# A change to a kernel

A Trainium2 kernel in Tile. Each change is traced through the code before it is run; then its result is given, and at the end why.

## The inputs

From the reference program:

~~~python
kernel_name = 'mk_seq_preln_d1_jaxref_r4_4589a2'
~~~

The reference program's inputs, by name, type and shape:

~~~text
L0_attn_hidden_states: float32 [4, 512, 512]
L0_attn_Wq: float32 [512, 1024]
L0_attn_Wk: float32 [512, 1024]
L0_attn_Wv: float32 [512, 2048]
L0_attn_Wg: float32 [512, 2048]
L0_attn_Ws: float32 [512, 1024]
L0_attn_Wo: float32 [2048, 512]
L0_attn_g_norm_weight: float32 [128]
L0_ffn_gate_w: float32 [512, 1536]
L0_ffn_up_w: float32 [512, 1536]
L0_ffn_down_w: float32 [1536, 512]
L0_ffn_gate_scale: float32 [1536]
L0_ffn_up_scale: float32 [1536]
L0_ffn_down_scale: float32 [512]
~~~

## The kernel

This version passes the check below.

~~~python
from contextlib import ExitStack
import concourse.bass as bass
import concourse.tile as tile
from concourse import mybir
from concourse._compat import with_exitstack
from concourse.masks import make_identity
F32 = mybir.dt.float32
F32R = mybir.dt.float32r
I32 = mybir.dt.int32
AF = mybir.ActivationFunctionType
ALU = mybir.AluOpType
AX = mybir.AxisListType
P = 128
EPS = 1e-5
@with_exitstack
def kernel_body(
    ctx: ExitStack,
    tc: tile.TileContext,
    x: bass.AP,
    Wq: bass.AP,
    Wk: bass.AP,
    Wv: bass.AP,
    Wg: bass.AP,
    Ws: bass.AP,
    Wo: bass.AP,
    g_norm: bass.AP,
    gate_w: bass.AP,
    up_w: bass.AP,
    down_w: bass.AP,
    gate_scale: bass.AP,
    up_scale: bass.AP,
    down_scale: bass.AP,
    out: bass.AP,
):
    nc = tc.nc
    B, T, D = x.shape
    DK = M = 64
    DV = 128
    H = Wq.shape[1] // DK
    FF = gate_w.shape[1]
    NT = T // P
    KC = D // P
    HG = 2
    NG = H // HG
    HM = HG * M
    HV = HG * DV
    NFC = FF // P
    QSCALE = DK ** -0.5
    const = ctx.enter_context(tc.tile_pool(name="const", bufs=1))
    resid = ctx.enter_context(tc.tile_pool(name="resid", bufs=1))
    wpool = ctx.enter_context(tc.tile_pool(name="wpool", bufs=2))
    one = ctx.enter_context(tc.tile_pool(name="one", bufs=1))
    two = ctx.enter_context(tc.tile_pool(name="two", bufs=2))
    dram = ctx.enter_context(tc.tile_pool(name="dram", bufs=1, space=bass.MemoryType.DRAM))
    ps = ctx.enter_context(tc.tile_pool(name="ps", bufs=2, space=bass.MemoryType.PSUM))
    ps1 = ctx.enter_context(tc.tile_pool(name="ps1", bufs=1, space=bass.MemoryType.PSUM))
    x1 = [resid.tile([P, NT, D], F32, tag=f"x1_{b}", name=f"x1_{b}") for b in range(B)]
    def load_x(b, split):
        src = x[b].rearrange("(n p) d -> p n d", p=P)
        if split:
            for n in range(NT):
                (nc.scalar if n % 2 else nc.sync).dma_start(x1[b][:, n, :], src[:, n, :])
        else:
            nc.sync.dma_start(x1[b], src)
    WCOLS = 3 * KC * HM + 2 * KC * HV + HG * D
    def cut(w, start, chunks, width):
        return w[:, start : start + chunks * width].rearrange("p (c n) -> p c n", c=chunks)
    def load_attn_weights(g):
        w = wpool.tile([P, WCOLS], F32, tag="w", name=f"wa_{g}")
        v, at = {}, 0
        for nm, src, width in (("s", Ws, HM), ("k", Wk, HM), ("q", Wq, HM), ("v", Wv, HV), ("g", Wg, HV)):
            v[nm] = cut(w, at, KC, width)
            at += KC * width
            nc.sync.dma_start(
                v[nm], src[:, g * width : (g + 1) * width].rearrange("(c p) n -> p c n", p=P)
            )
        v["o"] = cut(w, at, HG, D)
        nc.sync.dma_start(v["o"], Wo[g * HV : (g + 1) * HV, :].rearrange("(c p) n -> p c n", p=P))
        return v
    rounded = [
        dram.tile([P, 3, D], F32, tag=f"rounded_{c}", name=f"rounded_{c}") for c in range(NFC)
    ]
    CH = 3
    HOMES = (
        [("st", "kT", "qT"), ("e", "kn", "okT"), ("eT", "ok", "rzT")],
        [("v", "wT"), ("sg", "a0"), ("og", "a1")],
    )
    fw = {}
    def load_ffn_buffer(c0):
        w = wpool.tile([P, CH, 3, D], F32R, tag="w", name=f"wf_{c0}")
        for k in range(CH):
            nc.sync.dma_start(w[:, k].bitcast(F32), rounded[c0 + k])
            fw[c0 + k] = tuple(w[:, k, m, :] for m in range(3))
    def load_ffn_homes(c0, homes):
        for c, tags in enumerate(homes, c0):
            parts = []
            for tag in tags:
                n = 2 if len(tags) == 2 and not parts else 1
                m = len(parts)
                w = one.tile([P, n, D], F32R, tag=tag, name=f"wf_{c}_{m}")
                nc.sync.dma_start(w.bitcast(F32), rounded[c][:, m : m + n, :])
                parts += [w[:, i, :] for i in range(n)]
            fw[c] = tuple(parts)
    aw = {}
    load_x(0, True)
    aw[0] = load_attn_weights(0)
    for b in range(1, B):
        load_x(b, False)
    aw[1] = load_attn_weights(1)
    ident = const.tile([P, P], F32, tag="ident", name="ident")
    make_identity(nc, ident)
    tri = const.tile([P, P], F32, tag="tri", name="tri")
    nc.gpsimd.memset(tri, 1.0)
    nc.gpsimd.affine_select(
        out=tri,
        in_=tri,
        compare_op=ALU.is_ge,
        fill=0.0,
        base=0,
        pattern=[[1, P]],
        channel_multiplier=-1,
    )
    mhalf = const.tile([P, NT * HG], F32, tag="mhalf", name="mhalf")
    nc.gpsimd.memset(mhalf, -0.5)
    dsc = const.tile([P, D], F32, tag="dsc", name="dsc")
    NS = 2 * NFC + 1
    srow = const.tile([NS, P], F32, tag="srow", name="srow")
    scol = const.tile([P, NS], F32, tag="scol", name="scol")
    gwh = const.tile([P, 1], F32, tag="gwh", name="gwh")
    def load_scales():
        nc.gpsimd.dma_start(dsc, down_scale.partition_broadcast(P))
        nc.gpsimd.dma_start(srow[0:NFC, :], gate_scale.rearrange("(c p) -> c p", p=P))
        nc.gpsimd.dma_start(srow[NFC : 2 * NFC, :], up_scale.rearrange("(c p) -> c p", p=P))
        nc.gpsimd.dma_start(srow[2 * NFC : NS, :], g_norm.rearrange("(c p) -> c p", p=P))
    def scale_columns():
        pt = ps.tile([P, 512], F32, tag="tr", name="ps_scol")
        nc.tensor.transpose(pt[:, :NS], srow, ident[:NS, :NS])
        nc.vector.tensor_copy(scol, pt[:, :NS])
        nc.vector.tensor_scalar_mul(gwh, scol[:, 2 * NFC : NS], 0.5)
    xnT = [None] * B
    xlo = [None] * B
    def layernorm_T(b, which):
        src = x1[b]
        split = which == 2
        dst = resid.tile([P, KC, T], F32R if split else F32, tag=f"xnT_{b}", name=f"xnT{which}_{b}")
        low = resid.tile([P, KC, T], F32R, tag=f"xlo_{b}", name=f"xlo_{b}") if split else None
        stats = two.tile([P, NT, 6], F32, tag="stats", name=f"stats{which}_{b}")
        mv = two.tile([P, NT, 2], F32, tag="mv", name=f"mv{which}_{b}")
        rstd = two.tile([P, NT], F32, tag="rstd", name=f"rstd{which}_{b}")
        parts = [slice(n, n + 1) for n in range(NT)] if (b, which) == (0, 1) else [slice(0, NT)]
        def measure(part):
            for n in range(NT)[part]:
                nc.vector.bn_stats(stats[:, n, :], src[:, n, :])
                nc.vector.bn_aggr(mv[:, n, :], stats[:, n, :])
            nc.vector.tensor_scalar_add(rstd[:, part], mv[:, part, 1], EPS)
            nc.gpsimd.tensor_tensor(rstd[:, part], rstd[:, part], mhalf[:, part], ALU.pow)
        xn = {}
        def normalise(n):
            if n < len(parts):
                measure(parts[n])
            if 0 < n <= NT:
                n -= 1
                xn[n] = two.tile([P, D], F32, tag="xn", name=f"xn{which}_{b}_{n}")
                nc.vector.tensor_scalar(
                    xn[n], src[:, n, :], mv[:, n, 0:1], rstd[:, n : n + 1], ALU.subtract, ALU.mult
                )
        def step(n):
            pt = ps.tile([P, KC, P], F32, tag="tr", name=f"ps_xn{which}_{b}_{n}")
            for c in range(KC):
                nc.tensor.transpose(pt[:, c, :], xn[n][:, c * P : (c + 1) * P], ident)
            normalise(n + 3)
            cols = slice(n * P, (n + 1) * P)
            nc.scalar.copy(dst[:, :, cols], pt)
            if split:
                nc.vector.tensor_tensor(
                    low[:, :, cols], pt, dst[:, :, cols].bitcast(F32), ALU.subtract
                )
        for n in range(3):
            normalise(n)
        xnT[b], xlo[b] = dst, low
        return [lambda n=n: step(n) for n in range(NT)]
    steps = []
    def next_step():
        if steps:
            steps.pop(0)()
    def project_T(w, b, col0, name):
        pp = ps.tile([P, T], F32, tag="proj", name=name)
        for c in range(KC):
            nc.tensor.matmul(
                pp, w[:, c, col0 : col0 + P], xnT[b][:, c, :], start=(c == 0), stop=(c == KC - 1)
            )
        return pp
    def project_block(pp, w, b, half, r):
        n = 2 * half + r
        for c in range(KC):
            nc.tensor.matmul(
                pp[:, r, :],
                xnT[b][:, c, n * P : (n + 1) * P],
                w[:, c, :],
                start=(c == 0),
                stop=(c == KC - 1),
            )
    def transpose_4(src, name):
        pt = ps.tile([P, NT, P], F32, tag="tr", name=name)
        for n in range(NT):
            s = src[:, n, :] if len(src.shape) == 3 else src[:, n * P : (n + 1) * P]
            nc.tensor.transpose(pt[:, n, :], s, ident)
        return pt
    def diagonal_blocks(lT, rT, name):
        pa = [ps.tile([P, NT, P], F32, tag="att", name=f"ps_{name}_{h}") for h in range(HG)]
        for n in range(NT):
            cols = slice(n * P, (n + 1) * P)
            for h in range(HG):
                rows = slice(h * M, (h + 1) * M)
                nc.tensor.matmul(pa[h][:, n, :], lT[rows, cols], rT[rows, cols], start=True, stop=True)
        blocks = []
        for h in range(HG):
            a = one.tile([P, NT, P], F32, tag=f"a{h}", name=f"{name}_{h}")
            nc.vector.tensor_tensor(a, pa[h], tri.unsqueeze(1).to_broadcast([P, NT, P]), ALU.mult)
            blocks.append(a)
        return blocks
    def add_up(state, pt):
        nc.vector.tensor_copy(state[:, 0, :], pt[:, 0, :])
        for n in range(1, NT - 1):
            nc.vector.tensor_tensor(state[:, n, :], pt[:, n, :], state[:, n - 1, :], ALU.add)
    def states(left, right, width, name):
        pt = ps.tile([P, NT - 1, width], F32, tag="tr", name=name)
        for n in range(NT - 1):
            for h in range(HG):
                nc.tensor.matmul(
                    pt[h * M : (h + 1) * M, n, :],
                    left[:, n, h * M : (h + 1) * M],
                    right[:, n, h * width : (h + 1) * width],
                    start=True,
                    stop=True,
                )
        return pt
    NH = NT * HG
    LAST = f"{NG - 1}_{B - 1}"
    def attention_unit(g, b, before, beside):
        u = f"{g}_{b}"
        w = aw[g]
        pp = project_T(w["s"], b, 0, f"ps_s_{u}")
        st = one.tile([P, T], F32, tag="st", name=f"st_{u}")
        nc.vector.tensor_scalar(st, pp, 32.0, -32.0, ALU.min, ALU.max)
        eT = one.tile([P, T], F32, tag="eT", name=f"eT_{u}")
        nc.scalar.activation(eT, st, AF.Exp)
        pp = project_T(w["k"], b, 0, f"ps_k_{u}")
        kT = one.tile([P, T], F32, tag="kT", name=f"kT_{u}")
        nc.scalar.copy(kT, pp)
        rzT = one.tile([P, T], F32, tag="rzT", name=f"rzT_{u}")
        nc.vector.tensor_tensor_scan(rzT, eT, eT, 0.0, ALU.add, ALU.max)
        nc.vector.reciprocal(rzT, rzT)
        pp = project_T(w["q"], b, 0, f"ps_q_{u}")
        qT = one.tile([P, T], F32, tag="qT", name=f"qT_{u}")
        nc.scalar.mul(qT, pp, QSCALE)
        pt = transpose_4(eT, f"ps_e_{u}")
        e = one.tile([P, NT, HM], F32, tag="e", name=f"e_{u}")
        nc.vector.tensor_copy(e, pt)
        pt = transpose_4(kT, f"ps_kn_{u}")
        kn = one.tile([P, NT, HM], F32, tag="kn", name=f"kn_{u}")
        nc.scalar.copy(kn, pt)
        v = one.tile([P, NT, HV], F32, tag="v", name=f"v_{u}")
        pp = ps.tile([P, 2, HV], F32, tag="proj", name=f"ps_v_{u}_0")
        project_block(pp, w["v"], b, 0, 0)
        project_block(pp, w["v"], b, 0, 1)
        nc.scalar.copy(v[:, 0:2, :], pp)
        pt = states(kn, e, M, f"ps_sk_{u}")
        sk = one.tile([P, NT - 1, M], F32, tag="sk", name=f"sk_{u}")
        for work in beside:
            work()
        add_up(sk, pt)
        a = diagonal_blocks(kT, qT, f"a_{u}")
        pp = ps.tile([P, 2, HV], F32, tag="proj", name=f"ps_v_{u}_1")
        project_block(pp, w["v"], b, 1, 0)
        project_block(pp, w["v"], b, 1, 1)
        nc.scalar.copy(v[:, 2:4, :], pp)
        next_step()
        if before is not None:
            oT = one.tile([P, HG, T], F32, tag="oT", name=f"oT_{u}")
            transpose_output(oT, *before, 0)
        pok = ps1.tile([P, T], F32, tag="acc", name=f"ps_ok_{u}")
        for n in range(1, NT):
            cols = slice(n * P, (n + 1) * P)
            for h in range(HG):
                rows = slice(h * M, (h + 1) * M)
                nc.tensor.matmul(
                    pok[rows, cols], sk[rows, n - 1, :], qT[rows, cols], start=(n == 1), stop=False
                )
        for n in range(NT):
            for h in range(HG):
                rows = slice(h * M, (h + 1) * M)
                nc.tensor.matmul(
                    pok[rows, n * P : (n + 1) * P],
                    e[:, n, rows],
                    a[h][:, n, :],
                    start=False,
                    stop=(n == NT - 1),
                )
        okT = one.tile([P, T], F32, tag="okT", name=f"okT_{u}")
        nc.vector.tensor_tensor(okT, pok, rzT, ALU.mult)
        psv = states(e, v, DV, f"ps_sv_{u}")
        sv = one.tile([P, NT - 1, DV], F32, tag="sv", name=f"sv_{u}")
        add_up(sv, psv)
        next_step()
        sg = one.tile([P, NT, HV], F32, tag="sg", name=f"sg_{u}")
        def gate(half, pp):
            th = two.tile([P, 2, HV], F32, tag="ez", name=f"th_{u}_{half}")
            nc.scalar.activation(th, pp, AF.Tanh, scale=0.5)
            nc.vector.scalar_tensor_tensor(
                sg[:, 2 * half : 2 * half + 2, :], th, 1.0, pp, ALU.add, ALU.mult
            )
        pg = [ps.tile([P, 2, HV], F32, tag="proj", name=f"ps_g_{u}_{half}") for half in range(2)]
        project_block(pg[0], w["g"], b, 0, 0)
        pt = transpose_4(okT, f"ps_okn_{u}").rearrange("p n (h m) -> p (n h) m", m=M)
        mx = two.tile([P, NH], F32, tag="mx", name=f"mx_{u}")
        nc.vector.tensor_reduce(mx, pt, AX.X, ALU.max)
        ok = one.tile([P, NH, M], F32, tag="ok", name=f"ok_{u}")
        nc.vector.tensor_tensor(ok, pt, mx.unsqueeze(2).to_broadcast([P, NH, M]), ALU.subtract)
        nc.scalar.activation(ok, ok, AF.Exp)
        sm = two.tile([P, NH], F32, tag="sm", name=f"sm_{u}")
        nc.vector.tensor_reduce(sm, ok, AX.X, ALU.add)
        nc.vector.scalar_tensor_tensor(sm, sm, EPS, sm, ALU.mult, ALU.mult)
        project_block(pg[0], w["g"], b, 0, 1)
        gate(0, pg[0])
        if before is not None:
            transpose_output(oT, *before, 1)
        project_block(pg[1], w["g"], b, 1, 0)
        pt = transpose_4(ok.rearrange("p (n h) m -> p n (h m)", h=HG), f"ps_w_{u}")
        wT = one.tile([P, T], F32, tag="wT", name=f"wT_{u}")
        nc.vector.tensor_tensor(wT, pt.rearrange("p n t -> p (n t)"), rzT, ALU.mult)
        project_block(pg[1], w["g"], b, 1, 1)
        gate(1, pg[1])
        bb = diagonal_blocks(eT, wT, f"b_{u}")
        next_step()
        if before is not None:
            project_output(before[0], before[1], oT)
        else:
            next_step()
        po = ps1.tile([P, HG, NT, DV], F32, tag="acc", name=f"ps_ov_{u}")
        for n in range(1, NT):
            for h in range(HG):
                rows = slice(h * M, (h + 1) * M)
                nc.tensor.matmul(
                    po[:, h, n, :],
                    wT[rows, n * P : (n + 1) * P],
                    sv[rows, n - 1, :],
                    start=(n == 1),
                    stop=False,
                )
        for h in range(HG):
            for n in range(NT):
                nc.tensor.matmul(
                    po[:, h, n, :],
                    bb[h][:, n, :],
                    v[:, n, h * DV : (h + 1) * DV],
                    start=False,
                    stop=(n == NT - 1),
                )
        og = one.tile([P, HG, NT, DV], F32, tag="og", name=f"og_{u}")
        for h in range(HG):
            nc.scalar.activation(og[:, h], po[:, h], AF.Square)
        rs = two.tile([P, HG, NT], F32, tag="rs", name=f"rs_{u}")
        nc.vector.tensor_reduce(rs, og, AX.X, ALU.add)
        nc.vector.scalar_tensor_tensor(
            rs, rs, 1.0 / DV, sm.rearrange("p (n h) -> p h n", h=HG), ALU.mult, ALU.add
        )
        nc.gpsimd.tensor_tensor(rs, rs, mhalf.rearrange("p (h n) -> p h n", h=HG), ALU.pow)
        nc.vector.tensor_tensor(og, po, rs.unsqueeze(3).to_broadcast([P, HG, NT, DV]), ALU.mult)
        nc.gpsimd.tensor_tensor(og, og, sg.rearrange("p n (h v) -> p h n v", h=HG), ALU.mult)
        return g, b, og
    def transpose_output(oT, g, b, og, h):
        pt = transpose_4(og[:, h], f"ps_oT_{g}_{b}_{h}")
        nc.scalar.activation(oT[:, h, :], pt.rearrange("p n t -> p (n t)"), AF.Copy, scale=gwh)
    def project_output(g, b, oT):
        u = f"{g}_{b}"
        for n in range(NT):
            pp = ps.tile([P, D], F32, tag="proj", name=f"ps_o_{u}_{n}")
            for h in range(HG):
                nc.tensor.matmul(
                    pp,
                    oT[:, h, n * P : (n + 1) * P],
                    aw[g]["o"][:, h, :],
                    start=(h == 0),
                    stop=(h == HG - 1),
                )
            nc.vector.tensor_tensor(x1[b][:, n, :], x1[b][:, n, :], pp, ALU.add)
            if n == 1 and u != LAST:
                next_step()
        if b == B - 1:
            if g + 2 < NG:
                aw[g + 2] = load_attn_weights(g + 2)
            else:
                load_ffn_buffer((g + 2 - NG) * 2 * CH)
    QMAX = 464.0
    BIG = 3.0e38
    to_round = [(c, m) for c in range(NFC) for m in range(3)]
    staged = []
    def stage():
        if to_round:
            c, m = to_round.pop(0)
            cols = slice(c * P, (c + 1) * P)
            w = two.tile([P, D], F32, tag="qw", name=f"qw_{c}_{m}")
            if m < 2:
                src = (gate_w, up_w)[m][:, cols].rearrange("(c p) n -> p c n", p=P)
                nc.sync.dma_start(w.rearrange("p (c n) -> p c n", n=P), src)
            else:
                nc.sync.dma_start(w, down_w[cols, :])
            staged.append((c, m, w))
    def quantize():
        if not staged:
            return
        c, m, w = staged.pop(0)
        stage()
        a = one.tile([P, D], F32, tag="qa", name=f"qa_{c}_{m}")
        t = one.tile([P, D], F32, tag="qt", name=f"qt_{c}_{m}")
        nc.vector.tensor_scalar(t.bitcast(I32), w.bitcast(I32), 0x7FFFFFFF, None, ALU.bitwise_and)
        nc.vector.tensor_scalar(a.bitcast(I32), w.bitcast(I32), 0x7F800000, None, ALU.bitwise_and)
        nc.vector.tensor_scalar(t, t, QMAX, BIG, ALU.is_gt, ALU.mult)
        nc.vector.scalar_tensor_tensor(a, a, 2.0 ** -6, t, ALU.max, ALU.max)
        nc.vector.scalar_tensor_tensor(t, a, 1.5 * 2.0 ** 20, w, ALU.mult, ALU.add)
        q = one.tile([P, D], F32, tag="qq", name=f"qq_{c}_{m}")
        nc.vector.scalar_tensor_tensor(q, a, -1.5 * 2.0 ** 20, t, ALU.mult, ALU.add)
        nc.sync.dma_start(rounded[c][:, m, :], q)
    def project_split(w, b, name):
        pp = ps.tile([P, T], F32, tag="proj", name=name)
        for c in range(KC):
            for x in (xnT[b], xlo[b]):
                nc.tensor.matmul(
                    pp,
                    w[:, c * P : (c + 1) * P],
                    x[:, c, :],
                    start=(c == 0 and x is xnT[b]),
                    stop=(c == KC - 1 and x is xlo[b]),
                )
        return pp
    def ffn_hidden(b, c):
        u = f"{b}_{c}"
        gs = scol[:, c : c + 1]
        us = scol[:, NFC + c : NFC + c + 1]
        pg = project_split(fw[c][0], b, f"ps_fg_{u}")
        act = two.tile([P, T], F32, tag="ez", name=f"act_{u}")
        nc.scalar.activation(act, pg, AF.Silu, scale=gs)
        pu = project_split(fw[c][1], b, f"ps_fu_{u}")
        h = two.tile([P, T], F32, tag="h", name=f"h_{u}")
        nc.vector.scalar_tensor_tensor(h, pu, us, act, ALU.mult, ALU.mult)
        hi = two.tile([P, T], F32R, tag="qw", name=f"hi_{u}")
        nc.scalar.copy(hi, h)
        lo = one.tile([P, T], F32R, tag=("qa", "qt")[c % 2], name=f"lo_{u}")
        nc.vector.tensor_tensor(lo, h, hi.bitcast(F32), ALU.subtract)
        return hi, lo
    def ffn_down(b, c, parts, sums):
        def end(n):
            y = two.tile([P, D], F32, tag="xn", name=f"y_{b}_{n}")
            nc.vector.tensor_tensor(y, sums[n], dsc, ALU.mult)
            add = nc.vector if b == B - 1 and n % 2 else nc.gpsimd
            add.tensor_tensor(x1[b][:, n, :], x1[b][:, n, :], y, ALU.add)
            nc.sync.dma_start(out[b, n * P : (n + 1) * P, :], x1[b][:, n, :])
        for n in (2, 3, 0, 1):
            for k in range(2):
                nc.tensor.matmul(
                    sums[n],
                    parts[k][:, n * P : (n + 1) * P],
                    fw[c][2],
                    start=(c == 0 and k == 0),
                    stop=(c == NFC - 1 and k == 1),
                )
            if c == NFC - 1 and n > 1:
                end(n)
        if c == NFC - 1:
            for n in range(2):
                end(n)
    EVERY = {
        mybir.EngineType.PE,
        mybir.EngineType.DVE,
        mybir.EngineType.Activation,
        mybir.EngineType.Pool,
        mybir.EngineType.SP,
    }
    with tc.manual_schedule(engines=EVERY):
        for step in layernorm_T(0, 1):
            step()
        before = None
        for g in range(NG):
            for b in range(B):
                beside = []
                if g == 0 and b + 1 < B:
                    beside = [lambda: steps.extend(layernorm_T(b + 1, 1))]
                    if b == 0:
                        beside.append(load_scales)
                elif g == NG - 1 and b >= 2:
                    beside = [lambda: steps.extend(layernorm_T(b - 2, 2))]
                elif 0 < g < NG - 1:
                    beside = [quantize] * (2 if b % 2 else 1)
                if (g, b) == (0, B - 1):
                    beside = [stage]
                before = attention_unit(g, b, before, beside)
                if before[:2] == (0, 0):
                    scale_columns()
        assert not to_round and not staged
        prev = None
        for b in range(B):
            for c in range(NFC):
                h = ffn_hidden(b, c)
                if (b, c) == (0, 0):
                    load_ffn_homes(CH, HOMES[0])
                if (b, c) == (0, 1):
                    steps += layernorm_T(B - 2, 2)
                    oT = one.tile([P, HG, T], F32, tag="oT", name="oT_last")
                    for head in range(HG):
                        transpose_output(oT, *before, head)
                if (b, c) == (0, 2):
                    project_output(before[0], before[1], oT)
                    load_ffn_homes(3 * CH, HOMES[1])
                if (b, c) == (0, 6):
                    steps += layernorm_T(B - 1, 2)
                if prev is not None:
                    pb, pc, parts = prev
                    if pc == 0:
                        acc = ps1.tile([P, 2, D], F32, tag="acc", name=f"ps_fd_{pb}")
                        sums = [acc[:, n, :] for n in range(2)]
                        sums += [
                            ps.tile([P, D], F32, tag="att", name=f"ps_fe_{pb}_{n}") for n in range(2)
                        ]
                    ffn_down(pb, pc, parts, sums)
                if b == 0 and c > 1:
                    next_step()
                prev = (b, c, h)
        ffn_down(*prev, sums)
_INS = [
    "L0_attn_hidden_states",
    "L0_attn_Wq",
    "L0_attn_Wk",
    "L0_attn_Wv",
    "L0_attn_Wg",
    "L0_attn_Ws",
    "L0_attn_Wo",
    "L0_attn_g_norm_weight",
    "L0_ffn_gate_w",
    "L0_ffn_up_w",
    "L0_ffn_down_w",
    "L0_ffn_gate_scale",
    "L0_ffn_up_scale",
    "L0_ffn_down_scale",
]
_OUTS = [((4, 512, 512), "float32")]
def kernel(**inputs):
    import numpy as _np
    import concourse.bacc as _bacc
    import concourse.tile as _tile
    from concourse import mybir as _mybir
    from concourse.bass_utils import run_bass_kernel_spmd as _run
    nc = _bacc.Bacc("TRN2", target_bir_lowering=False, num_devices=1)
    arrays, args = {}, []
    for name in _INS:
        a = _np.ascontiguousarray(inputs[name])
        arrays[f"in_{name}_dram"] = a
        args.append(nc.dram_tensor(f"in_{name}_dram", a.shape, _mybir.dt.from_np(a.dtype), kind="ExternalInput").ap())
    for i, (shape, dtype) in enumerate(_OUTS):
        dt = _mybir.dt.from_np(_np.dtype(dtype))
        args.append(nc.dram_tensor(f"out_{i}_dram", shape, dt, kind="ExternalOutput").ap())
    with _tile.TileContext(nc) as tc:
        kernel_body(tc, *args)
    r = _run(nc, [arrays], core_ids=[0])
    got = tuple(r.results[0][f"out_{i}_dram"] for i in range(len(_OUTS)))
    return got[0]
~~~

## The check

Each version is built for the chip and then run in the instruction-level simulator with its race detector on. The run must end, and the outputs must be finite and agree with the reference within bounds. A version can fail by a data race, a semaphore race, a deadlock, NaN or inf, wrong values, a read of memory that it has not written, or a refusal by the build. The simulator fills memory that was never written with NaN and refuses most reads of bytes that still belong to an earlier tile. Tile gives a tile its slot at its first write; tiles of one tag take their slots in the order in which the code first writes them, while other ready work may be reordered; a deadlock over slots is found when the kernel is built.

## Change 1, to the kernel above

~~~diff
--- before.py
+++ after.py
@@ -83,7 +83,7 @@
     CH = 3
     HOMES = (
         [("st", "kT", "qT"), ("e", "kn", "okT"), ("eT", "ok", "rzT")],
-        [("v", "wT"), ("sg", "a0"), ("og", "a1")],
+        [("v", "wT"), ("oT", "a0"), ("og", "a1")],
     )
     fw = {}
     def load_ffn_buffer(c0):
@@ -183,9 +183,10 @@
     def next_step():
         if steps:
             steps.pop(0)()
-    def project_T(w, b, col0, name):
-        pp = ps.tile([P, T], F32, tag="proj", name=name)
-        for c in range(KC):
+    def project_T(w, b, col0, name, pp=None, chunks=None):
+        if pp is None:
+            pp = ps.tile([P, T], F32, tag="proj", name=name)
+        for c in chunks or range(KC):
             nc.tensor.matmul(
                 pp, w[:, c, col0 : col0 + P], xnT[b][:, c, :], start=(c == 0), stop=(c == KC - 1)
             )
@@ -303,15 +304,12 @@
         sv = one.tile([P, NT - 1, DV], F32, tag="sv", name=f"sv_{u}")
         add_up(sv, psv)
         next_step()
-        sg = one.tile([P, NT, HV], F32, tag="sg", name=f"sg_{u}")
-        def gate(half, pp):
-            th = two.tile([P, 2, HV], F32, tag="ez", name=f"th_{u}_{half}")
+        sg = [one.tile([P, T], F32, tag=f"sg{h}", name=f"sg_{u}_{h}") for h in range(HG)]
+        def gate(h, pp):
+            th = two.tile([P, T], F32, tag="ez", name=f"th_{u}_{h}")
             nc.scalar.activation(th, pp, AF.Tanh, scale=0.5)
-            nc.vector.scalar_tensor_tensor(
-                sg[:, 2 * half : 2 * half + 2, :], th, 1.0, pp, ALU.add, ALU.mult
-            )
-        pg = [ps.tile([P, 2, HV], F32, tag="proj", name=f"ps_g_{u}_{half}") for half in range(2)]
-        project_block(pg[0], w["g"], b, 0, 0)
+            nc.vector.scalar_tensor_tensor(sg[h], th, 1.0, pp, ALU.add, ALU.mult)
+        pg = project_T(w["g"], b, 0, f"ps_g_{u}_0", None, (0, 1))
         pt = transpose_4(okT, f"ps_okn_{u}").rearrange("p n (h m) -> p (n h) m", m=M)
         mx = two.tile([P, NH], F32, tag="mx", name=f"mx_{u}")
         nc.vector.tensor_reduce(mx, pt, AX.X, ALU.max)
@@ -321,16 +319,16 @@
         sm = two.tile([P, NH], F32, tag="sm", name=f"sm_{u}")
         nc.vector.tensor_reduce(sm, ok, AX.X, ALU.add)
         nc.vector.scalar_tensor_tensor(sm, sm, EPS, sm, ALU.mult, ALU.mult)
-        project_block(pg[0], w["g"], b, 0, 1)
-        gate(0, pg[0])
+        project_T(w["g"], b, 0, None, pg, (2, 3))
+        gate(0, pg)
         if before is not None:
             transpose_output(oT, *before, 1)
-        project_block(pg[1], w["g"], b, 1, 0)
+        pg = project_T(w["g"], b, DV, f"ps_g_{u}_1", None, (0, 1))
         pt = transpose_4(ok.rearrange("p (n h) m -> p n (h m)", h=HG), f"ps_w_{u}")
         wT = one.tile([P, T], F32, tag="wT", name=f"wT_{u}")
         nc.vector.tensor_tensor(wT, pt.rearrange("p n t -> p (n t)"), rzT, ALU.mult)
-        project_block(pg[1], w["g"], b, 1, 1)
-        gate(1, pg[1])
+        project_T(w["g"], b, DV, None, pg, (2, 3))
+        gate(1, pg)
         bb = diagonal_blocks(eT, wT, f"b_{u}")
         next_step()
         if before is not None:
@@ -367,11 +365,12 @@
         )
         nc.gpsimd.tensor_tensor(rs, rs, mhalf.rearrange("p (h n) -> p h n", h=HG), ALU.pow)
         nc.vector.tensor_tensor(og, po, rs.unsqueeze(3).to_broadcast([P, HG, NT, DV]), ALU.mult)
-        nc.gpsimd.tensor_tensor(og, og, sg.rearrange("p n (h v) -> p h n v", h=HG), ALU.mult)
-        return g, b, og
-    def transpose_output(oT, g, b, og, h):
+        return g, b, og, sg
+    def transpose_output(oT, g, b, og, sg, h):
         pt = transpose_4(og[:, h], f"ps_oT_{g}_{b}_{h}")
-        nc.scalar.activation(oT[:, h, :], pt.rearrange("p n t -> p (n t)"), AF.Copy, scale=gwh)
+        nc.vector.scalar_tensor_tensor(
+            oT[:, h, :], pt.rearrange("p n t -> p (n t)"), gwh, sg[h], ALU.mult, ALU.mult
+        )
     def project_output(g, b, oT):
         u = f"{g}_{b}"
         for n in range(NT):
@@ -434,6 +433,7 @@
                     stop=(c == KC - 1 and x is xlo[b]),
                 )
         return pp
+    KEPT = 3
     def ffn_hidden(b, c):
         u = f"{b}_{c}"
         gs = scol[:, c : c + 1]
@@ -444,30 +444,36 @@
         pu = project_split(fw[c][1], b, f"ps_fu_{u}")
         h = two.tile([P, T], F32, tag="h", name=f"h_{u}")
         nc.vector.scalar_tensor_tensor(h, pu, us, act, ALU.mult, ALU.mult)
-        hi = two.tile([P, T], F32R, tag="qw", name=f"hi_{u}")
+        if b == B - 1 and c >= NFC - KEPT:
+            both = resid.tile([P, 2, T], F32R, tag=f"xlo_{c - NFC + KEPT}", name=f"both_{u}")
+            hi, lo = both[:, 0, :], both[:, 1, :]
+        else:
+            hi = two.tile([P, T], F32R, tag="qw", name=f"hi_{u}")
+            lo = one.tile([P, T], F32R, tag=("qa", "qt")[c % 2], name=f"lo_{u}")
         nc.scalar.copy(hi, h)
-        lo = one.tile([P, T], F32R, tag=("qa", "qt")[c % 2], name=f"lo_{u}")
         nc.vector.tensor_tensor(lo, h, hi.bitcast(F32), ALU.subtract)
         return hi, lo
-    def ffn_down(b, c, parts, sums):
+    def ffn_down(b, chunks, sums):
         def end(n):
             y = two.tile([P, D], F32, tag="xn", name=f"y_{b}_{n}")
             nc.vector.tensor_tensor(y, sums[n], dsc, ALU.mult)
-            add = nc.vector if b == B - 1 and n % 2 else nc.gpsimd
+            add = nc.vector if b == B - 1 else nc.gpsimd
             add.tensor_tensor(x1[b][:, n, :], x1[b][:, n, :], y, ALU.add)
             nc.sync.dma_start(out[b, n * P : (n + 1) * P, :], x1[b][:, n, :])
+        last = chunks[-1][0] == NFC - 1
         for n in (2, 3, 0, 1):
-            for k in range(2):
-                nc.tensor.matmul(
-                    sums[n],
-                    parts[k][:, n * P : (n + 1) * P],
-                    fw[c][2],
-                    start=(c == 0 and k == 0),
-                    stop=(c == NFC - 1 and k == 1),
-                )
-            if c == NFC - 1 and n > 1:
+            for c, parts in chunks:
+                for k in range(2):
+                    nc.tensor.matmul(
+                        sums[n],
+                        parts[k][:, n * P : (n + 1) * P],
+                        fw[c][2],
+                        start=(c == 0 and k == 0),
+                        stop=(c == NFC - 1 and k == 1),
+                    )
+            if last and n > 1:
                 end(n)
-        if c == NFC - 1:
+        if last:
             for n in range(2):
                 end(n)
     EVERY = {
@@ -498,7 +504,7 @@
                 if before[:2] == (0, 0):
                     scale_columns()
         assert not to_round and not staged
-        prev = None
+        prev, kept = None, []
         for b in range(B):
             for c in range(NFC):
                 h = ffn_hidden(b, c)
@@ -512,7 +518,7 @@
                 if (b, c) == (0, 2):
                     project_output(before[0], before[1], oT)
                     load_ffn_homes(3 * CH, HOMES[1])
-                if (b, c) == (0, 6):
+                if (b, c) == (1, 0):
                     steps += layernorm_T(B - 1, 2)
                 if prev is not None:
                     pb, pc, parts = prev
@@ -522,11 +528,14 @@
                         sums += [
                             ps.tile([P, D], F32, tag="att", name=f"ps_fe_{pb}_{n}") for n in range(2)
                         ]
-                    ffn_down(pb, pc, parts, sums)
-                if b == 0 and c > 1:
+                    if pb == B - 1 and pc >= NFC - KEPT:
+                        kept.append((pc, parts))
+                    else:
+                        ffn_down(pb, [(pc, parts)], sums)
+                if c > 1:
                     next_step()
                 prev = (b, c, h)
-        ffn_down(*prev, sums)
+        ffn_down(B - 1, kept + [(c, h)], sums)
 _INS = [
     "L0_attn_hidden_states",
     "L0_attn_Wq",
~~~

### Trace

1. The hunks in order.
 - `HOMES`: the FFN home pair ("sg","a0") becomes ("oT","a0"), pool `one`.
 - `project_T`: takes an existing `pp` and a subset of chunks; tag "proj".
 - Gate: `sg` becomes two [P,T] tiles under "sg0"/"sg1", holding the gate transposed; the projections are split (0,1) and (2,3).
 - The GpSimd multiply by `sg` goes; `transpose_output` multiplies on VectorE with `gwh` and `sg[h]`.
 - `ffn_hidden`: for b=3, c≥9, `hi`/`lo` live in a [P,2,T] tile under "xlo_0..2".
 - `ffn_down`: takes a list of chunks, loops n outside chunks; the last batch's adds all go to VectorE.
 - Driver: `kept`; `layernorm_T(B - 1, 2)` moves from (0,6) to (1,0); `next_step` runs for every b.

2. Sizes. B=4, T=D=512, so NT=KC=4. The loads at c0 = 0, 3, 6, 9 with CH=3 give NFC=12. The rounding work is 36 pieces at 6 per middle g, hence 6 middle groups and NG=8. This agrees with `assert not to_round`.

3. Is the split gate projection a sound accumulation group? Chunks (0,1) give start at c=0, and (2,3) give stop at c=3, into the same `pp`. Between the halves only "tr" tiles are written by the PE, in other PSUM tiles, so no `start` clears this bank's bits. "proj" has two slots, and `pg` is the only one held across the gap. The output is gate column by token, [128, 512] fp32, one bank. Sound.

4. Does `transpose_output` match the layouts? `transpose_4(og[:, h])` gives [dv, t]; `sg[h]` is [dv, t] for columns h*128 on; `gwh` is [P,1] over dv. The multiplication commutes with the transpose. VectorE gets one PSUM tensor input, one SBUF tensor and a pointer scalar; the Trainium skill's PSUM page allows at most one tensor input from PSUM. In `gate`, `th` is SBUF and `pp` PSUM, likewise legal.

5. Can "sg0"/"sg1" with one buffer lock up? Unit u writes `sg[0]` in `gate(0, pg)`. The previous unit's `sg[0]` is read in `transpose_output(oT, *before, 0)`, which is earlier in the unit. The previous `sg[1]` is read by `transpose_output(oT, *before, 1)`, between gate(0) and `gate(1, pg)`. Both reads come before the new write. The argument count fits: `before` is (g, b, og, sg) and `h` follows. `gwh` is written by `scale_columns` after unit (0,0), and first read in unit (0,1).

6. The home in "oT": `load_ffn_homes(3 * CH, HOMES[1])` comes right after `project_output(before[0], before[1], oT)` at (0,2), the last reader of `oT_last`. A [P,2,D] tile is 4096 B, as is oT. sg0+sg1 are 2048+2048 B, equal to the old sg. Space does not grow.

7. The kept tiles: c=9,10,11 map to xlo_0, xlo_1, xlo_2. At b=3 those low parts were last read by the FFN of batches 0, 1, 2, which is over in PE order. 4096 B fits the 8192 B slot. `kept` receives (9) at iteration (3,10) and (10) at (3,11); the final call adds (11). Each sum has its start at c=0 and stop at c=11. Complete.

8. Now the moved layernorm. For which=2, `parts` is one slice, so `normalise(0)` only measures, `normalise(1)` writes `xn[0]`, and `normalise(2)` writes `xn[1]`. Both are `two.tile(..., tag="xn")`, and `two` has bufs=2. On return from `layernorm_T` both "xn" slots are held until `step(0)` and `step(1)` run their transposes.

9. Who else uses "xn"? `end(n)`: `y = two.tile([P, D], F32, tag="xn", ...)`. It is called in the `ffn_down` whose last chunk is 11. For batch 0 that is `prev == (0, 11, h)`, handled in iteration (1,0).

10. Iteration (1,0) by hand, in code order. `ffn_hidden(1, 0)` runs. Then `if (b, c) == (1, 0): steps += layernorm_T(B - 1, 2)` writes xn[0] and xn[1]: two slots, both full. Then `ffn_down(0, [(11, parts)], sums)` reaches `end(2)` and writes y_0_2, needing xn[0]'s slot. Then `if c > 1: next_step()` is false at c=0. At (1,1) it is false too. `step(0)`, which holds the only reads of xn[0], is first called at the end of (1,2).

11. Could the PE reach the transposes of `step(0)` despite the blocked VectorE write? `manual_schedule(engines=EVERY)` names all five engines, and the text uses it to keep the code's order on each. In PE order before those transposes stand: ffn_hidden(1,1), then at (1,1) `ffn_down(1, [(0, parts)])`. The latter writes first n=2, `ps_fe_1_0` under tag "att" with two slots, both held by ps_fe_0_0 and ps_fe_0_1. ps_fe_0_0 is freed only when `nc.vector.tensor_tensor(y, sums[n], dsc, ALU.mult)` for y_0_2 has read it. So the circle is: y_0_2 waits for xn[0] to be released; the release waits for the transposes of step(0); those stand behind the matmul into ps_fe_1_0; that matmul waits for y_0_2.

12. Is there another way out? VectorE stands at y_0_2, so `h` of (1,1) is also behind it, and ffn_down(1,1) at (1,2), again before step(0), needs it. "acc" has one buffer and ps_fd_1 needs y_0_0 and y_0_1. Every path needs y_0_2. A later first write cannot overtake an earlier one of its tag, so y cannot take a slot before xn[0].

13. Why the old place worked: queued at (0,6), the four steps popped at c=6..9 of b=0, and all xn tiles were released before the y tiles at (1,0). The steps of `layernorm_T(B - 2, 2)` pop at (0,2)..(0,5) in either version, so nothing leftover alters the count at (1,0).

14. Weighing. The gate rewrite, the homes and the kept tiles close on the lines quoted; the riskiest of them, the reuse of xlo_0..2, follows the last reads. The "xn" circle is certain on any order that keeps the code's PE sequence, and it arises while slots are assigned, so it should be met during the build, before any value is computed. The forecast is a deadlock over slots.

Verdict before the run: it deadlocks (chance of passing: 3 in 100).

### Result

The version deadlocked.

~~~text
DeadlockException: Deadlock detected!
Tile ps_fe_1_0_8469 (needed by I-8471, InstMatmult from kernel.py::467) is waiting for a slot of tag 'att' of pool 'ps' (bufs=2); all of that tag's slots are held by ps_fe_0_0_7959, ps_fe_0_1_7960.
Tile y_0_2_8420 (needed by I-8421, InstTensorTensor from kernel.py::459) is waiting for a slot of tag 'xn' of pool 'two' (bufs=2); all of that tag's slots are held by xn2_3_0_8414, xn2_3_1_8416.
If the tiles on a line above must be live at the same time, raise bufs= for their tag or give some of them another tag.
  line 571, in kernel: with _tile.TileContext(nc) as tc:
~~~

## Trying a fix

Step 11 found it: y_0_2_8420 lacks a slot of 'xn', both held by xn2_3_0_8414 and xn2_3_1_8416, while ps_fe_1_0_8469 lacks one of 'att', held by ps_fe_0_0_7959 and ps_fe_0_1_7960. The layernorm must be queued after the four y tiles of batch 0 are written, so (1, 1).

~~~diff
--- before.py
+++ after.py
@@ -519,5 +519,5 @@
                     project_output(before[0], before[1], oT)
                     load_ffn_homes(3 * CH, HOMES[1])
-                if (b, c) == (1, 0):
+                if (b, c) == (1, 1):
                     steps += layernorm_T(B - 1, 2)
                 if prev is not None:
~~~

All four y tiles of batch 0 are first written in (1, 0), before xn2_3_0 and xn2_3_1 claim their slots in (1, 1). Their reads by the adds on GpSimd depend on nothing later. The four steps pop at (1, 2) to (1, 5), long before y_1_2 in (2, 0) and batch 3's FFN. No tile or byte is added. The remaining risk is a second fault in the gate rewrite or the kept tiles, which the build never reached; their slots and layouts close on recounting. Chance of passing: 90 in 100.

The patched version passed the check.

The run confirms that queueing the layernorm at (1, 1) ends the deadlock and that the rest of change 1 passes the check with it; the patched version was not run on a chip. It cures the fault: the four steps are called at (1, 2) to (1, 5) from either place, and only the statistics and the first two xn tiles move one iteration later, past the y tiles of batch 0. "must be queued after the four y tiles" is too strong: (0, 6) worked before them. "which the build never reached" is false of the gate rewrite, whose code precedes the waiting y_0_2.

## Why change 1 failed

The deciding rule, that a tile takes its slot at its first write, in code order within a tag, comes from the stated check. The passing kernel was protected by queueing at (0,6): its four steps ran at c = 6 to 9, so both slots of the tag were free again before any y of batch 0 was written.

On a chip. The build stops while the instructions are being ordered, so no program exists and nothing reaches a chip.

The trace in hindsight. Steps 8 to 11 decided it, and they hold. The message prints the two waits for slots and their four holders; that the release stands behind the matmul which waits is read from the code.

Recounted: 12 chunks, 36 pieces at 6 per middle group, pops of the old placement at c = 6 to 9; all agree. Step 2's NG=8 is not fixed by the assert alone: it asks only for at least six middle groups, so at least eight groups, and the deadlock does not rest on that number.

Step 11 read `manual_schedule(engines=EVERY)` as fixing each engine's code order, and no printed line defines that call; the result fits the reading. The patched version, which keeps the gate rewrite, the "oT" home and the kept tiles, settles for this check the doubts closed in steps 3 to 7.

To carry over. When a prefetch that fills all slots of a shared tag is moved, list the next first writes of that tag in code order, and check that the instructions releasing the slots do not stand behind work that needs one of those writes.
